# A change to a kernel

A Trainium2 kernel in Tile. Each change is traced through the code before it is run; then its result is given, and at the end why.

## The inputs

From the reference program:

~~~python
kernel_name = 'mk_metaformer_d2_conv_nchw128_67af74'
~~~

The reference program's inputs, by name, type and shape:

~~~text
x: float32 [4, 128, 128, 128]
L0_conv_w_off: float32 [18, 128, 3, 3]
L0_conv_w_conv: float32 [128, 128, 3, 3]
L0_ffn_router_w: float32 [128, 8]
L0_ffn_router_b: float32 [8]
L0_ffn_expert_w: float32 [8, 128, 128]
L0_ffn_expert_b: float32 [8, 128]
L1_conv_alphas: float32 [128, 128]
L1_conv_betas: float32 [128, 128]
L1_ffn_gate_w: float32 [64, 128]
L1_ffn_gate_b: float32 [64]
L1_ffn_weight1: float32 [64, 129, 512]
L1_ffn_weight2: float32 [64, 513, 128]
~~~

## The kernel

This version passes the check below. Parts that the changes do not touch are left out, as marked.

~~~python
from contextlib import ExitStack
import concourse.bass as bass
import concourse.tile as tile
from concourse import mybir
from concourse.masks import make_identity
from concourse._compat import with_exitstack
F32 = mybir.dt.float32
I32 = mybir.dt.int32
U32 = mybir.dt.uint32
AF = mybir.ActivationFunctionType
ALU = mybir.AluOpType
AX = mybir.AxisListType
PSUM = bass.MemoryType.PSUM
DRAM = bass.MemoryType.DRAM
P = 128
NB = 4
NTOK = P * P
E0 = 8
E1 = 64
HID = 512
NJ = HID // P
TOPK = 8
TAPS = 9
EPS_C = 1e-6
EPS_T = 1e-5
RB = 8
# ... lines 27 to 37 stand in the diff
    def __getattr__(self, name):
        issue = getattr(self.engine, name)
        def issued(*args, **kwargs):
            return self.tc.keep_in_program_order(issue(*args, **kwargs))
        return issued
class Engines:
    def __init__(self, tc):
        nc = tc.nc
# ... lines 46 to 51 stand in the diff
        y, z = 1 + 2 * g, 126 - 2 * g
        groups.append(([y, y + 1, z, z + 1], [3, 2, 1, 0], [(0, y, 2), (2, z, 2)]))
    groups.append(([63, 64, 65, 0], [2, 1, 0, 3], [(0, 63, 3), (3, 0, 1)]))
    return groups
@with_exitstack
def metaformer_kernel(
    ctx: ExitStack,
    tc: tile.TileContext,
    x: bass.AP,
    w_off: bass.AP,
    w_conv: bass.AP,
    router_w: bass.AP,
    router_b: bass.AP,
    expert_w: bass.AP,
    expert_b: bass.AP,
    alphas: bass.AP,
    gate_w: bass.AP,
    gate_b: bass.AP,
    weight1: bass.AP,
    weight2: bass.AP,
    out: bass.AP,
):
    nc = tc.nc
    out_cm = out.rearrange("b c h w -> b c (h w)")
    const = ctx.enter_context(tc.tile_pool(name="const", bufs=1))
    dram = ctx.enter_context(tc.tile_pool(name="dram", bufs=1, space=DRAM))
    ident = const.tile([P, P], F32, name="ident")
    make_identity(nc, ident)
    eps_c = const.tile([P, 1], F32, name="eps_c")
    nc.vector.memset(eps_c, EPS_C)
    eps_t = const.tile([P, 1], F32, name="eps_t")
    nc.vector.memset(eps_t, EPS_T)
    x2_d = dram.tile([NB * NTOK, P], F32, name="x2_d")
    log_d = [dram.tile([2 * E1, NTOK], F32, name=f"log_d{p}") for p in range(NB // 2)]
    def rstd_of(pool, mv, n, eps, tag):
        r = pool.tile([P, n], F32, name=f"{tag}_rs", tag=f"{tag}_rs")
        nc.scalar.activation(r, mv[:, :, 1], AF.Sqrt, bias=eps)
        nc.vector.reciprocal(r, r)
        return r
    def layernorm(pool, src, dst, n, eps, tag):
        st = pool.tile([P, n, 6], F32, name=f"{tag}_st", tag=f"{tag}_st")
        mv = pool.tile([P, n, 2], F32, name=f"{tag}_mv", tag=f"{tag}_mv")
        for i in range(n):
            nc.vector.bn_stats(st[:, i, :], src(i))
            nc.vector.bn_aggr(mv[:, i, :], st[:, i, :])
        r = rstd_of(pool, mv, n, eps, tag)
        nb = pool.tile([P, n], F32, name=f"{tag}_nb", tag=f"{tag}_nb")
        nc.vector.scalar_tensor_tensor(nb, mv[:, :, 0], -1.0, r, ALU.mult, ALU.mult)
        for i in range(n):
            nc.scalar.activation(
                dst(i), src(i), AF.Identity, bias=nb[:, i : i + 1], scale=r[:, i : i + 1]
            )
    with ExitStack() as main:
        wts = main.enter_context(tc.tile_pool(name="wts", bufs=1))
# ... lines 106 to 120 stand in the diff
                self.table = tabs.tile([TW * TC, 2 * P], F32, name=f"table{b}", tag="table")
# ... lines 122 to 131 stand in the diff
                    out=self.xc[t], in_=x[self.b, :, t * RB : (t + 1) * RB, :]
                )
            def border(self):
                eng.sync.dma_start(
                    out=self.grid[0:P, 0 : TC : TC - 1, :],
                    in_=zeros.rearrange("p (j e) -> p j e", j=2),
                )
                eng.sync.dma_start(
                    out=self.grid[P:TW, 0 : TC : TC - 1, :],
                    in_=zeros[0:1].rearrange("p (j e) -> p j e", j=2),
                )
        first = Image(0)
        first.load(0)
        first.load(1)
        woff_sb = wts.tile([P, TAPS, 32], F32, name="woff_sb")
        nc.vector.memset(woff_sb, 0.0)
        nc.sync.dma_start(out=woff_sb[:, :, 0 : 2 * TAPS], in_=w_off)
        wconv_sb = wts.tile([P, TAPS, P], F32, name="wconv_sb")
        nc.sync.dma_start(out=wconv_sb, in_=w_conv)
        rw_sb = wts.tile([P, E0], F32, name="rw_sb")
        nc.sync.dma_start(out=rw_sb, in_=router_w)
        rb_bc = wts.tile([P, E0], F32, name="rb_bc")
        nc.sync.dma_start(out=rb_bc, in_=router_b.unsqueeze(0).to_broadcast([P, E0]))
        ew_sb = wts.tile([P, E0, P], F32, name="ew_sb")
        nc.sync.dma_start(out=ew_sb, in_=expert_w.rearrange("e d c -> d e c"))
        eb_sb = wts.tile([4 * E0, 4, P], F32, name="eb_sb")
        nc.vector.memset(eb_sb, 0.0)
        for s in range(4):
            nc.sync.dma_start(out=eb_sb[s * E0 : (s + 1) * E0, s, :], in_=expert_b)
# ... lines 161 to 167 left out
        nc.sync.dma_start(out=gb_sb, in_=gate_b.unsqueeze(1))
        flip = wts.tile([P, P], F32, name="flip")
        nc.gpsimd.memset(flip, 0.0)
        for base in (0, -P):
            nc.gpsimd.affine_select(
                out=flip,
                in_=flip,
                compare_op=ALU.not_equal,
                fill=1.0,
                base=base,
                pattern=[[1, P]],
                channel_multiplier=1,
            )
        by_i = wts.tile([P, CB, 3, 3], I32, name="by_i")
        nc.gpsimd.iota(by_i, pattern=[[1, CB], [1, 3], [0, 3]], base=0, channel_multiplier=0)
        by = wts.tile([P, CB, TAPS], F32, name="by")
        nc.vector.tensor_copy(by, by_i.rearrange("p y a b -> p y (a b)"))
        bx_i = wts.tile([P, 3, 3], I32, name="bx_i")
        nc.gpsimd.iota(bx_i, pattern=[[0, 3], [1, 3]], base=0, channel_multiplier=1)
        bx = wts.tile([P, TAPS], F32, name="bx")
        nc.vector.tensor_copy(bx, bx_i.rearrange("p a b -> p (a b)"))
        e_i = wts.tile([P, E0], I32, name="e_i")
        nc.gpsimd.iota(e_i, pattern=[[1, E0]], base=0, channel_multiplier=0)
        e_f = wts.tile([P, E0], F32, name="e_f")
        nc.vector.tensor_copy(e_f, e_i)
        def stats_tile(pool, n, tag):
            return pool.tile([P, n, 2], F32, name=f"{tag}_mv", tag=f"{tag}_mv")
        def stats(pool, src, mv, tag):
            st = pool.tile([P, 6], F32, name=f"{tag}_st", tag=f"{tag}_st")
            eng.vector.bn_stats(st, src)
            eng.vector.bn_aggr(mv, st)
# ... lines 199 to 205 stand in the diff
            return r, nb
        def normalise(src, dst, n, rn):
            r, nb = rn
            for i in range(n):
                eng.scalar.activation(
                    dst(i), src(i), AF.Identity, bias=nb[:, i : i + 1], scale=r[:, i : i + 1]
                )
        def transposes(src, n, by=None):
            tr = bank([P, n, P], "tr")
            for i in range(n):
                if by is None:
                    eng.tensor.transpose(tr[:, i, :], src(i), ident)
                else:
                    eng.tensor.matmul(
# ... lines 220 to 226 stand in the diff
            if t == 0:
                eng.vector.memset(xp[:, 0:2, :], 0.0)
                eng.vector.memset(ent[:, 0, :], 0.0)
            if last:
                eng.vector.memset(xp[:, 2:3, :], 0.0)
                eng.vector.memset(ent[:, 1, :], 0.0)
            else:
                eng.vector.memset(xp[:, 2:, 0 : P + 2 : P + 1], 0.0)
                if t == 0 and 0 not in im.xc:
                    im.load(0)
# ... lines 237 to 274 stand in the diff
            )
# ... lines 276 to 304 stand in the diff
            for a, z in ((y0, cut), (cut, y1)):
                if z > a:
                    c = a // CB
                    if c not in im.off:
                        im.off[c] = pa.tile(
                            [P, CB, 2 * TAPS], F32, name=f"off{im.b}_{c}", tag="off"
                        )
                    i = a - (i0 - 1)
                    eng.vector.tensor_copy(
# ... lines 314 to 321 stand in the diff
            up = pt.tile([P, CB, TAPS], F32, name=f"up{which}", tag="up")
            w = pt.tile([P, 2, CB, TAPS], F32, name=f"w{which}", tag=f"w{which}")
# ... lines 324 to 337 stand in the diff
            off = im.off.pop(q).rearrange("p y (k d) -> p y k d", d=2)
            py = pt.tile([P, CB, TAPS], F32, name="py", tag="py")
            eng.vector.scalar_tensor_tensor(
                py, by, float(q * CB), off[:, :, :, 0], ALU.add, ALU.add
            )
            px = pt.tile([P, CB, TAPS], F32, name="px", tag="px")
# ... lines 344 to 350 stand in the diff
            eng.vector.tensor_copy(im.index[:, rows, :], xlo)
            im.weight[q] = pw.tile(
                [P, CB, TAPS, 4], F32, name=f"weight{im.b}_{q}", tag="weight", bufs=3 * P // CB // 2
# ... lines 354 to 378 stand in the diff
                self.rows, self.minus, self.runs = rows, minus, runs
            def begin(self):
# ... lines 381 to 437 stand in the diff
                            stop=(v == 3),
# ... lines 439 to 480 stand in the diff
            i8 = pb.tile([P, 4, E0], U32, name="i8", tag="i8")
            for s in range(4):
                eng.vector.max(out=m8[:, s, :], in_=lg[:, s, :])
# ... lines 484 to 498 stand in the diff
                oh.rearrange("p s j e -> p (s j) e"),
                e_f.unsqueeze(1).to_broadcast([P, 8, E0]),
# ... lines 501 to 506 stand in the diff
                share.rearrange("p s j -> p (s j)").unsqueeze(2).to_broadcast([P, 8, E0]),
                ALU.mult,
# ... lines 509 to 541 stand in the diff
                        pe[:, e, :],
                        gate[:, s, 4 * h + e : 4 * h + e + 1],
                        x1[:, s, :],
# ... lines 545 to 598 stand in the diff
                    out=log_d[b // 2][h : h + E1, y * P : (y + n) * P],
                    in_=lq[:, s : s + n, :].rearrange("p s c -> p (s c)"),
# ... lines 601 to 670 stand in the diff
    inv_sum = []
    poolT = keep.tile([P, E1, NB], F32, name="poolT")
    with ExitStack() as top:
        big = top.enter_context(tc.tile_pool(name="big", bufs=1))
        sm = top.enter_context(tc.tile_pool(name="sm", bufs=1))
        p_k = top.enter_context(tc.tile_pool(name="p_k", bufs=2, space=PSUM))
        for p in range(NB // 2):
            lo = keep.tile([P, NTOK], F32, name=f"chosen{p}")
            for h in range(4):
                c = slice(h * NTOK // 4, (h + 1) * NTOK // 4)
                nc.sync.dma_start(out=lo[:, c], in_=log_d[p][:, c])
            m8 = sm.tile([P, TOPK], F32, name="km8", tag="km8")
            nc.vector.max(out=m8, in_=lo)
            i8 = sm.tile([P, TOPK], U32, name="ki8", tag="ki8")
            nc.vector.max_index(out=i8, in_max=m8, in_values=lo)
            rest = big.tile([P, NTOK], F32, name="rest", tag="rest")
            nc.vector.match_replace(
                out=rest, in_to_replace=m8, in_values=lo, imm_value=LOWEST
            )
            nc.vector.tensor_tensor(rest, rest, lo, ALU.not_equal)
            nmax = sm.tile([P, 1], F32, name="nmax", tag="nmax")
            nc.vector.tensor_scalar(nmax, m8[:, 0:1], -1.0, None, ALU.mult)
            tot = sm.tile([P, 1], F32, name="tot", tag="tot")
            nc.scalar.activation(lo, lo, AF.Exp, bias=nmax, accum_out=tot)
            nc.vector.tensor_tensor(lo, lo, rest, ALU.mult)
            inv = keep.tile([P, 1], F32, name=f"inv{p}")
            nc.vector.reciprocal(inv, tot)
            chosen.append(lo)
            inv_sum.append(inv)
            val = sm.tile([P, TOPK], F32, name="val", tag="val")
            nc.scalar.activation(val, m8, AF.Exp, bias=nmax)
            nc.vector.tensor_scalar(val, val, inv, None, ALU.mult)
            base = sm.tile([P, 1], F32, name="base", tag="base")
            for h in range(2):
                nc.vector.memset(base[h * E1 : (h + 1) * E1], float((2 * p + h) * NTOK))
            fi = sm.tile([P, TOPK], F32, name="fi", tag="fi")
            nc.vector.tensor_copy(fi, i8)
            nc.vector.tensor_scalar(fi, fi, base, None, ALU.add)
# ... lines 709 to 711 left out
            for k in range(TOPK):
                nc.gpsimd.indirect_dma_start(
                    out=tok[:, k, :],
                    out_offset=None,
                    in_=x2_d,
                    in_offset=bass.IndirectOffsetOnAxis(ap=gi[:, k : k + 1], axis=0),
                )
            layernorm(sm, lambda i: tok[:, i, :], lambda i: tok[:, i, :], TOPK, eps_t, "k")
            nc.vector.tensor_tensor(
                tok, tok, val.unsqueeze(2).to_broadcast([P, TOPK, P]), ALU.mult
            )
            pooled = sm.tile([P, P], F32, name="pooled", tag="pooled")
            nc.vector.tensor_reduce(pooled, tok.rearrange("p k c -> p c k"), AX.X, ALU.add)
            pk = p_k.tile([P, 2, E1], F32, name="pk", tag="pk")
            nc.tensor.transpose(pk.rearrange("p b e -> p (b e)"), pooled, ident)
            nc.scalar.copy(
                poolT[:, :, 2 * p : 2 * p + 2], pk.rearrange("p b e -> p e b")
            )
    outT = keep.tile([P, NB, E1], F32, name="outT")
    with ExitStack() as ffn:
        wp = ffn.enter_context(tc.tile_pool(name="wp", bufs=2))
        fp = ffn.enter_context(tc.tile_pool(name="fp", bufs=1))
        p_h = ffn.enter_context(tc.tile_pool(name="p_h", bufs=2, space=PSUM))
        p_o = ffn.enter_context(tc.tile_pool(name="p_o", bufs=1, space=PSUM))
        p_b = ffn.enter_context(tc.tile_pool(name="p_b", bufs=2, space=PSUM))
# ... lines 737 to 741 left out
        for j in range(NJ):
            pbt = p_b.tile([P, E1], F32, name="pbt", tag="pbt")
            nc.tensor.transpose(pbt, b1[:, j * P : (j + 1) * P], ident[:E1, :E1])
# ... lines 745 to 747 left out
        nc.tensor.transpose(pbt, b2, ident[:E1, :E1])
        nc.vector.tensor_copy(b2T, pbt)
        EC = 4
        po = p_o.tile([P, E1, NB], F32, name="po2", tag="po2")
        for c in range(E1 // EC):
            ce = slice(c * EC, (c + 1) * EC)
# ... lines 754 to 761 left out
            ph = p_h.tile([P, EC, NJ, NB], F32, name="ph", tag="ph")
# ... lines 763 to 771 left out
            hb = wp.tile([P, EC * NJ, NB], F32, name="hb", tag="hb")
            nc.vector.tensor_tensor(
# ... lines 774 to 777 left out
                .unsqueeze(2)
                .to_broadcast([P, EC * NJ, NB]),
                ALU.add,
            )
            nc.scalar.activation(hb, hb, AF.Gelu)
            for e in range(EC):
                for j in range(NJ):
                    nc.tensor.matmul(
                        po[:, c * EC + e, :],
# ... lines 787 to 791 left out
        nc.vector.tensor_tensor(
            outT.rearrange("p b e -> p e b"),
            po,
            b2T.unsqueeze(2).to_broadcast([P, E1, NB]),
            ALU.add,
        )
    with ExitStack() as fin:
        fi = fin.enter_context(tc.tile_pool(name="fin", bufs=3))
        fo = fin.enter_context(tc.tile_pool(name="fo", bufs=1))
        p_f = fin.enter_context(tc.tile_pool(name="p_f", bufs=4, space=PSUM))
        for p in range(NB // 2):
            px = p_f.tile([P, P], F32, name="px2", tag="pf")
            nc.tensor.transpose(
                px, outT[:, 2 * p : 2 * p + 2, :].rearrange("p b e -> p (b e)"), ident
            )
            for h in range(2):
# ... lines 808 to 810 left out
                part = slice(h * E1, (h + 1) * E1)
                nc.vector.tensor_scalar(
                    mine[part], px[part], inv_sum[p][part], None, ALU.mult
                )
                for t in range(P // RB):
                    xt = fi.tile([P, RB, P], F32, name="xt", tag="xt")
                    r0 = b * NTOK + t * RB * P
                    nc.sync.dma_start(
                        out=xt,
                        in_=x2_d[r0 : r0 + RB * P, :].rearrange("(y x) c -> x y c", x=P),
                    )
                    ob = fi.tile([P, RB, P], F32, name="ob", tag="ob")
                    for g in range(RB // 4):
                        c0 = (t * RB + 4 * g) * P
# ... lines 825 to 832 left out
                        for i in range(4):
                            nc.tensor.matmul(
                                pf[:, i, :],
                                lhsT=xt[:, 4 * g + i, :],
                                rhs=ident,
# ... lines 838 to 842 left out
                        else:
                            nc.scalar.copy(ob[:, 4 * g : 4 * g + 4, :], pf)
                    nc.scalar.dma_start(
                        out=out_cm[b, :, t * RB * P : (t + 1) * RB * P],
                        in_=ob.rearrange("p y x -> p (y x)"),
                    )
def kernel(**inputs):
    import numpy as np
    import concourse.bacc as bacc
    from concourse.bass_utils import run_bass_kernel_spmd
    w_off = inputs["L0_conv_w_off"].transpose(1, 2, 3, 0).reshape(P, TAPS, 2 * TAPS)
    w_conv = inputs["L0_conv_w_conv"].transpose(1, 2, 3, 0).reshape(P, TAPS, P)
# ... lines 855 to 870 left out
    for name, a in given.items():
        a = np.ascontiguousarray(a)
        arrays[f"in_{name}"] = a
        args.append(
            nc.dram_tensor(
                f"in_{name}", a.shape, mybir.dt.from_np(a.dtype), kind="ExternalInput"
            ).ap()
        )
    args.append(nc.dram_tensor("out_0", (NB, P, P, P), F32, kind="ExternalOutput").ap())
# ... lines 880 to 883 left out
~~~

## The check

Each version is built for the chip and then run in the instruction-level simulator with its race detector on. The run must end, and the outputs must be finite and agree with the reference within bounds. A version can fail by a data race, a semaphore race, a deadlock, NaN or inf, wrong values, a read of memory that it has not written, or a refusal by the build. The simulator fills memory that was never written with NaN and refuses most reads of bytes that still belong to an earlier tile. Tile gives a tile its slot at its first write; tiles of one tag take their slots in the order in which the code first writes them, while other ready work may be reordered; a deadlock over slots is found when the kernel is built.

## Change 1, to the kernel above

~~~diff
--- before.py
+++ after.py
@@ -27,11 +27,12 @@
 CB = 16
 TW = P + 1
 TC = P + 2
-SPARE = 12
+AHEAD = 9
+FILLS = 3
+BLOCK = 56
 LOWEST = -3.0e38
-HALFWAY = "halfway"
+FILL = "fill"
 DONE = "done"
-PIECES = 229
 class InOrder:
     def __init__(self, tc, engine):
         self.tc, self.engine = tc, engine
@@ -46,6 +47,32 @@
         self.tensor, self.vector = InOrder(tc, nc.tensor), InOrder(tc, nc.vector)
         self.scalar, self.gpsimd = InOrder(tc, nc.scalar), InOrder(tc, nc.gpsimd)
         self.sync = InOrder(tc, nc.sync)
+class Turns:
+    def __init__(self):
+        self.slot = 0
+        self.hop = 1
+        self.jobs = []
+    def start(self, job):
+        self.jobs.append([job, self.slot, False])
+    def resume(self, one):
+        what = next(one[0], DONE)
+        if what is DONE:
+            self.jobs.remove(one)
+            return False
+        one[2] = what is FILL
+        one[1] = self.slot + (0 if one[2] else what)
+        return True
+    def steps(self):
+        for one in self.jobs[:]:
+            while one[1] <= self.slot and not one[2]:
+                if not self.resume(one):
+                    break
+    def fills(self, room):
+        for one in self.jobs[:]:
+            while one[2] and room > 0:
+                room -= 1
+                if not self.resume(one):
+                    break
 def row_groups():
     groups = []
     for g in range(31):
@@ -106,15 +133,17 @@
         pa = main.enter_context(tc.tile_pool(name="pa", bufs=2))
         pt = main.enter_context(tc.tile_pool(name="pt", bufs=1))
         pw = main.enter_context(tc.tile_pool(name="pw", bufs=2))
-        pg = main.enter_context(tc.tile_pool(name="pg", bufs=3))
+        pg = main.enter_context(tc.tile_pool(name="pg", bufs=AHEAD))
         pb = main.enter_context(tc.tile_pool(name="pb", bufs=2))
-        p_x = main.enter_context(tc.tile_pool(name="p_x", bufs=4, space=PSUM))
-        p_t = main.enter_context(tc.tile_pool(name="p_t", bufs=3, space=PSUM))
-        p_cv = main.enter_context(tc.tile_pool(name="p_cv", bufs=1, space=PSUM))
+        p_x = main.enter_context(tc.tile_pool(name="p_x", bufs=2 * FILLS, space=PSUM))
+        p_s = main.enter_context(tc.tile_pool(name="p_s", bufs=1, space=PSUM))
         tabs = main.enter_context(tc.tile_pool(name="tabs", bufs=2, space=DRAM))
         def bank(shape, name):
             return p_x.tile(shape, F32, name=name, tag="bank")
         eng = Engines(tc)
+        turns = Turns()
+        sums = p_s.tile([P, 4, P], F32, name="sums")
+        small = p_s.tile([P, 4, P], F32, name="small")
         class Image:
             def __init__(self, b):
                 self.b = b
@@ -122,10 +151,11 @@
                 self.grid = self.table.rearrange("(i j) e -> i j e", j=TC)
                 self.index = pw.tile([P, P, TAPS], I32, name=f"index{b}", tag="index")
                 self.weight = {}
-                self.xp = None
-                self.ent = None
                 self.off = {}
                 self.xc = {}
+                self.tails = {}
+                self.normed = 0
+                self.done = 0
             def load(self, t):
                 self.xc[t] = pa.tile([P, RB, P], F32, name="xc", tag="xc")
                 eng.sync.dma_start(
@@ -199,7 +229,7 @@
         def scales(pool, mv, n, eps, tag):
             r = pool.tile([P, n], F32, name=f"{tag}_rs", tag=f"{tag}_rs")
             eng.scalar.activation(r, mv[:, :, 1], AF.Sqrt, bias=eps)
-            yield
+            yield 1
             eng.vector.reciprocal(r, r)
             nb = pool.tile([P, n], F32, name=f"{tag}_nb", tag=f"{tag}_nb")
             eng.vector.scalar_tensor_tensor(nb, mv[:, :, 0], -1.0, r, ALU.mult, ALU.mult)
@@ -220,7 +250,9 @@
                         tr[:, i, :], lhsT=src(i), rhs=by, is_transpose=True, start=True, stop=True
                     )
             return tr
-        def block(im, t, together):
+        def block(im, t):
+            while im.done < t - 1:
+                yield 1
             last = t == P // RB
             xp = pa.tile([P, RB + 2, P + 2], F32, name=f"xp{im.b}_{t}", tag="xp")
             ent = pa.tile([P, RB + 1, P], F32, name=f"ent{im.b}_{t}", tag="ent")
@@ -237,38 +269,47 @@
                 xc = im.xc.pop(t)
                 if (t + 1) * RB < P and t + 1 not in im.xc:
                     im.load(t + 1)
+            im.tails[t] = (ent[:, RB, :], xp[:, RB : RB + 2, :])
+            halves = []
             def half(h):
+                yield FILL
                 tr = transposes(lambda i: xc[:, 4 * h + i, :], 4)
-                yield
+                yield turns.hop
+                raw = pa.tile([P, 4, P], F32, name="raw", tag="raw")
+                eng.scalar.copy(raw, tr)
+                yield 1
                 mv = stats_tile(pa, 4, "a")
                 for i in range(4):
-                    stats(pa, tr[:, i, :], mv[:, i, :], "a")
+                    stats(pa, raw[:, i, :], mv[:, i, :], "a")
+                    if i == 1 and turns.hop > 1:
+                        yield 1
+                yield 1
                 rn = yield from scales(pa, mv, 4, eps_c, "a")
-                yield
-                normalise(lambda i: tr[:, i, :], lambda i: ent[:, 1 + 4 * h + i, :], 4, rn)
-                yield
+                yield 1
+                normalise(lambda i: raw[:, i, :], lambda i: ent[:, 1 + 4 * h + i, :], 4, rn)
+                yield 1
+                yield FILL
                 tr = transposes(lambda i: ent[:, 1 + 4 * h + i, :], 4)
-                yield
+                yield turns.hop
                 eng.scalar.copy(xp[:, 2 + 4 * h : 6 + 4 * h, 1 : P + 1], tr)
+                halves.append(h)
             if not last:
-                yield
-                if together:
-                    pair = [half(0), half(1)]
-                    while pair:
-                        pair = [one for one in pair if next(one, DONE) is not DONE]
-                        if pair:
-                            yield
-                else:
-                    yield from half(0)
-                    yield from half(1)
+                yield 1
+                turns.start(half(0))
+                yield turns.hop
+                turns.start(half(1))
+                while len(halves) < 2:
+                    yield 1
+            while im.normed < t:
+                yield 1
             if t > 0:
-                eng.scalar.copy(ent[:, 0, :], im.ent)
-                eng.scalar.copy(xp[:, 0:2, :], im.xp[:, RB : RB + 2, :])
-            im.xp = xp
+                before = im.tails.pop(t - 1)
+                eng.scalar.copy(ent[:, 0, :], before[0])
+                eng.scalar.copy(xp[:, 0:2, :], before[1])
+            im.normed = t + 1
             n = 1 if last else RB
             i0 = t * RB
-            im.ent = ent[:, RB, :]
-            yield
+            yield 1
             pairs = ent[:, 0:2, :].rearrange("p i c -> p (i c)").unsqueeze(1)
             pairs = bass.AP(
                 pairs.tensor, pairs.offset, [pairs.ap[0], [P, n], [1, 2 * P]]
@@ -276,29 +317,34 @@
             eng.sync.dma_start(
                 out=im.grid[i0 : i0 + n, 1 : P + 1, :].rearrange("i x e -> x i e"), in_=pairs
             )
-            yield HALFWAY
+            while im.done < t:
+                yield 1
             m = 1 if last else 2
-            po = bank([P, 2, P], "po")
-            for k in range(TAPS):
-                for j in range(1 if last else 4):
-                    y = j + k // 3
-                    eng.tensor.matmul(
-                        po[32 * j : 32 * j + 32, 0:m, :],
-                        lhsT=woff_sb[:, k, :],
-                        rhs=xp[:, y : y + 4 * m - 3 : 4, k % 3 : k % 3 + P],
-                        start=(k == 0),
-                        stop=(k == TAPS - 1),
-                    )
-                if k % 3 == 2:
-                    yield
             q = 32 if last else P
             os = pa.tile([P, 2, P], F32, name="os", tag="os")
-            eng.scalar.copy(os[0:q, 0:m, :], po[0:q, 0:m, :])
-            yield
+            for i in range(m):
+                po = small[:, 1, :]
+                for k in range(TAPS):
+                    for j in range(1 if last else 4):
+                        y = j + k // 3 + 4 * i
+                        eng.tensor.matmul(
+                            po[32 * j : 32 * j + 32, :],
+                            lhsT=woff_sb[:, k, :],
+                            rhs=xp[:, y, k % 3 : k % 3 + P],
+                            start=(k == 0),
+                            stop=(k == TAPS - 1),
+                        )
+                    if k % 3 == 2 and k + 1 < TAPS and turns.hop > 1:
+                        yield 1
+                yield turns.hop
+                eng.scalar.copy(os[0:q, i, :], po[0:q, :])
+            im.done = t + 1
+            yield 1
+            yield FILL
             tr = bank([P, 2, P], "tr")
             for i in range(m):
                 eng.tensor.transpose(tr[:, i, 0:q], os[0:q, i, :], ident[0:q, 0:q])
-            yield
+            yield turns.hop
             o = tr.rearrange("p i (j o) -> p (i j) o", o=32)
             y0, y1 = max(i0 - 1, 0), i0 - 1 + n
             cut = min(y1, (y0 // CB + 1) * CB)
@@ -314,8 +360,9 @@
                         im.off[c][:, a % CB : a % CB + z - a, :], o[:, i : i + z - a, 0 : 2 * TAPS]
                     )
             if y1 % CB == 0 or (y0 // CB) != (y1 - 1) // CB:
-                yield
+                yield 1
                 yield from positions(im, y0 // CB)
+            im.left -= 1
         def axis_of(pos, which):
             lo = pt.tile([P, CB, TAPS], F32, name=f"lo{which}", tag=f"lo{which}")
             li = pt.tile([P, CB, TAPS], I32, name=f"li{which}", tag="li")
@@ -324,14 +371,14 @@
             eng.vector.tensor_scalar(pos, pos, 0.0, float(TW), ALU.max, ALU.min)
             eng.vector.tensor_copy(li, pos)
             eng.vector.tensor_copy(lo, li)
-            yield
+            yield 1
             eng.vector.tensor_tensor(up, lo, pos, ALU.is_gt)
             eng.vector.tensor_tensor(lo, lo, up, ALU.subtract)
             eng.vector.tensor_scalar(lo, lo, float(TW - 1), None, ALU.min)
-            yield
+            yield 1
             eng.vector.tensor_tensor(w[:, 1], pos, lo, ALU.subtract)
             eng.vector.tensor_scalar(w[:, 0], w[:, 1], -1.0, 1.0, ALU.mult, ALU.add)
-            yield
+            yield 1
             return lo, w
         def positions(im, q):
             rows = slice(q * CB, (q + 1) * CB)
@@ -344,7 +391,7 @@
             eng.vector.tensor_tensor(
                 px, off[:, :, :, 1], bx.unsqueeze(1).to_broadcast([P, CB, TAPS]), ALU.add
             )
-            yield
+            yield 1
             ylo, wy = yield from axis_of(py, "y")
             xlo, wx = yield from axis_of(px, "x")
             eng.vector.scalar_tensor_tensor(xlo, ylo, float(TC), xlo, ALU.mult, ALU.add)
@@ -354,25 +401,17 @@
             )
             for s in range(4):
                 if s % 2 == 0:
-                    yield
+                    yield 1
                 eng.vector.tensor_tensor(
                     im.weight[q][:, :, :, s], wy[:, s % 2], wx[:, s // 2], ALU.mult
                 )
-        def table_of(im, together):
-            under_way = []
+        def table_of(im, pitch):
+            base = turns.slot
+            im.left = P // RB + 1
             for t in range(P // RB + 1):
-                under_way.append(block(im, t, together))
-                halfway = False
-                while not halfway:
-                    for one in list(under_way):
-                        try:
-                            halfway = next(one) == HALFWAY or halfway
-                        except StopIteration:
-                            under_way.remove(one)
-                    yield
-            for one in under_way:
-                for _ in one:
-                    yield
+                while turns.slot < base + int(t * pitch):
+                    yield 1
+                turns.start(block(im, t))
         class Group:
             def __init__(self, im, rows, minus, runs):
                 self.im, self.b = im, im.b
@@ -381,57 +420,64 @@
                 self.xg = pb.tile([P, 4, P], F32, name="xg", tag="xg")
                 for s, y, n in self.runs:
                     eng.sync.dma_start(out=self.xg[:, s : s + n, :], in_=x[self.b, :, y : y + n, :])
-            def sums(self):
-                self.pc = p_cv.tile([P, 4, P], F32, name="pc", tag="pc")
-                self.x1 = pb.tile([P, 4, P], F32, name="x1", tag="x1", bufs=6)
-                self.mv = stats_tile(pb, 4, "b")
+            def pair(self, h):
+                yield turns.hop
+                if h == 0:
+                    self.x1 = pb.tile([P, 4, P], F32, name="x1", tag="x1", bufs=7)
+                    self.mv = stats_tile(pb, 4, "b")
+                eng.scalar.copy(self.x1[:, 2 * h : 2 * h + 2, :], sums[:, 2 * h : 2 * h + 2, :])
+                for s in (2 * h, 2 * h + 1):
+                    yield 1
+                    stats(pb, self.x1[:, s, :], self.mv[:, s, :], "b")
+                if h == 1:
+                    yield 1
+                    turns.start(mixed(self))
         class Row:
             def __init__(self, group, s):
                 self.group, self.s = group, s
                 self.y = group.rows[s]
-            def gather(self):
-                self.g = pg.tile([P, TAPS, 4, P], F32, name="g", tag="g")
-                for k in range(TAPS):
-                    eng.gpsimd.indirect_dma_start(
-                        out=self.g[:, k].rearrange("p s c -> p (s c)"),
-                        out_offset=None,
-                        in_=self.group.im.table,
-                        in_offset=bass.IndirectOffsetOnAxis(
-                            ap=self.group.im.index[:, self.y, k : k + 1], axis=0
-                        ),
-                    )
+            def weights(self):
+                c = 4 * TAPS * (self.s % 3)
+                self.w = small[:, 0, c : c + 4 * TAPS]
+                w = self.group.im.weight[self.y // CB]
+                eng.scalar.copy(self.w, w[:, self.y % CB].rearrange("p k s -> p (k s)"))
         class Chunk:
             def __init__(self, row, k0):
                 self.row, self.k0 = row, k0
                 self.shared = k0 > 0
-            def weights(self):
-                self.tr = p_t.tile([P, 4, P], F32, name="trg", tag="trg")
-                w, y = self.row.group.im.weight[self.row.y // CB], self.row.y
+            def gather(self):
+                self.g = pg.tile([P, 3, 4, P], F32, name="g", tag="g")
+                for i in range(3):
+                    k = self.k0 + i
+                    eng.gpsimd.indirect_dma_start(
+                        out=self.g[:, i].rearrange("p s c -> p (s c)"),
+                        out_offset=None,
+                        in_=self.row.group.im.table,
+                        in_offset=bass.IndirectOffsetOnAxis(
+                            ap=self.row.group.im.index[:, self.row.y, k : k + 1], axis=0
+                        ),
+                    )
+            def weighted(self):
                 n = 2 if self.shared else 3
-                self.w = self.tr[:, 3, 0 : 4 * n]
-                eng.scalar.copy(
-                    self.w,
-                    w[:, y % CB, self.k0 : self.k0 + n, :].rearrange("p k s -> p (k s)"),
-                )
-            def weighted(self):
-                k = slice(self.k0, self.k0 + (2 if self.shared else 3))
-                gf = self.row.g[:, k].rearrange("p k s c -> p (k s) c")
+                gf = self.g[:, 0:n].rearrange("p k s c -> p (k s) c")
+                w = self.row.w[:, 4 * self.k0 : 4 * (self.k0 + n)]
                 eng.vector.tensor_tensor(
-                    gf, gf, self.w.unsqueeze(2).to_broadcast(list(gf.shape)), ALU.mult
+                    gf, gf, w.unsqueeze(2).to_broadcast(list(gf.shape)), ALU.mult
                 )
             def weighted_too(self):
-                g, y = self.row.g[:, self.k0 + 2], self.row.y
+                g, y = self.g[:, 2], self.row.y
                 w = self.row.group.im.weight[y // CB]
                 for v in range(4):
                     eng.scalar.activation(
                         g[:, v, :], g[:, v, :], AF.Copy, scale=w[:, y % CB, self.k0 + 2, v : v + 1]
                     )
             def summed(self):
+                self.tr = bank([P, 3, P], "trg")
                 for i in range(3):
                     for v in range(4):
                         eng.tensor.matmul(
                             self.tr[:, i, :],
-                            lhsT=self.row.g[:, self.k0 + i, v, :],
+                            lhsT=self.g[:, i, v, :],
                             rhs=ident,
                             is_transpose=True,
                             start=(v == 0),
@@ -439,42 +485,44 @@
                         )
             def moved(self):
                 self.sT = pb.tile([P, 3, P], F32, name="sT", tag="sT", bufs=3)
-                eng.scalar.copy(self.sT, self.tr[:, 0:3, :])
+                eng.scalar.copy(self.sT, self.tr)
             def convolved(self):
                 group, s = self.row.group, self.row.s
-                pc = group.pc[:, s, :]
                 if self.k0 == 0:
-                    eng.tensor.matmul(pc, lhsT=group.xg[:, s, :], rhs=ident, start=True, stop=False)
+                    eng.tensor.matmul(
+                        sums[:, s, :],
+                        lhsT=group.xg[:, s, :],
+                        rhs=ident,
+                        start=True,
+                        stop=False,
+                    )
                 for i in range(3):
                     eng.tensor.matmul(
-                        pc,
+                        sums[:, s, :],
                         lhsT=self.sT[:, i, :],
                         rhs=wconv_sb[:, self.k0 + i, :],
                         start=False,
                         stop=(self.k0 + i == TAPS - 1),
                     )
-            def kept(self):
-                group, s = self.row.group, self.row.s
-                eng.scalar.copy(group.x1[:, s, :], group.pc[:, s, :])
-            def measured(self):
-                group, s = self.row.group, self.row.s
-                stats(pb, group.x1[:, s, :], group.mv[:, s, :], "b")
+                if self.k0 + 3 == TAPS and s % 2 == 1:
+                    turns.start(group.pair(s // 2))
         def mixed(group):
             b, x1, minus, runs = group.b, group.x1, group.minus, group.runs
             rn = yield from scales(pb, group.mv, 4, eps_t, "b")
-            yield
+            yield 1
             tn = pb.tile([P, 4, P], F32, name="tn", tag="tn")
             normalise(lambda i: x1[:, i, :], lambda i: tn[:, i, :], 4, rn)
-            yield
+            yield 1
+            yield FILL
             tr = transposes(lambda i: tn[:, i, :], 4)
-            yield
+            yield turns.hop
             tnT = pb.tile([P, 4, P], F32, name="tnT", tag="tnT", bufs=3)
             eng.scalar.copy(tnT, tr)
-            yield
-            pl = bank([P, 4, E0], "pl")
+            yield 1
+            pl = small[:, 2, 0 : 4 * E0].rearrange("p (s e) -> p s e", e=E0)
             for s in range(4):
                 eng.tensor.matmul(pl[:, s, :], lhsT=tnT[:, s, :], rhs=rw_sb, start=True, stop=True)
-            yield
+            yield turns.hop
             lg = pb.tile([P, 4, E0], F32, name="lg", tag="lg")
             eng.vector.tensor_tensor(lg, pl, rb_bc.unsqueeze(1).to_broadcast([P, 4, E0]), ALU.add)
             m8 = pb.tile([P, 4, E0], F32, name="m8", tag="m8")
@@ -484,15 +532,15 @@
             share = pb.tile([P, 4, 2], F32, name="share", tag="share")
             e2 = pb.tile([P, 4], F32, name="e2", tag="e2")
             eng.vector.tensor_tensor(e2, m8[:, :, 1], m8[:, :, 0], ALU.subtract)
+            yield 1
             eng.scalar.activation(e2, e2, AF.Exp)
-            yield
             for s in range(4):
                 eng.vector.max_index(out=i8[:, s, :], in_max=m8[:, s, :], in_values=lg[:, s, :])
             ix = pb.tile([P, 4, 2], F32, name="ix", tag="ix")
             eng.vector.tensor_copy(ix, i8[:, :, 0:2])
+            yield 1
             eng.vector.tensor_scalar(share[:, :, 0], e2, 1.0, None, ALU.add)
             eng.vector.reciprocal(share[:, :, 0], share[:, :, 0])
-            yield
             eng.vector.tensor_tensor(share[:, :, 1], e2, share[:, :, 0], ALU.mult)
             oh = pb.tile([P, 4, 2, E0], F32, name="oh", tag="oh")
             eng.vector.tensor_tensor(
@@ -501,6 +549,7 @@
                 ix.rearrange("p s j -> p (s j)").unsqueeze(2).to_broadcast([P, 8, E0]),
                 ALU.is_equal,
             )
+            yield 1
             eng.vector.tensor_tensor(
                 oh.rearrange("p s j e -> p (s j) e"),
                 oh.rearrange("p s j e -> p (s j) e"),
@@ -509,33 +558,39 @@
             )
             gate = pb.tile([P, 4, E0], F32, name="gate", tag="gate")
             eng.vector.tensor_tensor(gate, oh[:, :, 0, :], oh[:, :, 1, :], ALU.add)
-            yield
-            pg_t = bank([4 * E0, P], "pg_t")
+            yield 1
+            pg_t = small[0 : 4 * E0, 3, :]
             eng.tensor.transpose(pg_t, gate.rearrange("p s e -> p (s e)"), ident)
-            yield
+            yield turns.hop
             gT = pb.tile([4 * E0, P], F32, name="gT", tag="gT")
             eng.scalar.copy(gT, pg_t)
-            yield
-            pbias = bank([P, 4, P], "pbias")
-            eng.tensor.matmul(pbias, lhsT=gT, rhs=eb_sb, start=True, stop=True)
-            yield
-            eng.vector.tensor_tensor(x1, x1, pbias, ALU.add)
-            def expert_half(n):
-                pe = bank([P, 4, P], "pe")
-                h = n % 2
-                eng.tensor.matmul(
-                    pe,
-                    lhsT=tnT[:, n // 2, :],
-                    rhs=ew_sb[:, 4 * h : 4 * h + 4, :],
-                    start=True,
-                    stop=True,
-                )
-                return pe
+            yield 1
+            filled = []
+            def experts():
+                for n in range(9):
+                    yield FILL
+                    pe = bank([P, 4, P], "pe")
+                    h = (n - 1) % 2
+                    eng.tensor.matmul(
+                        pe,
+                        lhsT=tnT[:, (n - 1) // 2, :] if n else gT,
+                        rhs=ew_sb[:, 4 * h : 4 * h + 4, :] if n else eb_sb,
+                        start=True,
+                        stop=True,
+                    )
+                    filled.append((turns.slot + turns.hop, pe))
+                    yield 1
+            turns.start(experts())
             mv = stats_tile(pb, 4, "c")
-            pe = expert_half(0)
-            for n in range(8):
-                yield
-                s, h = n // 2, n % 2
+            for n in range(9):
+                yield 1
+                while not filled or filled[0][0] > turns.slot:
+                    yield 1
+                pe = filled.pop(0)[1]
+                if n == 0:
+                    eng.vector.tensor_tensor(x1, x1, pe, ALU.add)
+                    continue
+                s, h = (n - 1) // 2, (n - 1) % 2
                 for e in range(4):
                     eng.vector.scalar_tensor_tensor(
                         x1[:, s, :],
@@ -545,54 +600,59 @@
                         ALU.mult,
                         ALU.add,
                     )
-                pe = expert_half(n + 1) if n < 7 else None
                 if h == 1:
                     stats(pb, x1[:, s, :], mv[:, s, :], "c")
+            yield 1
             rn = yield from scales(pb, mv, 4, eps_c, "c")
-            yield
+            yield 1
             xn1 = pb.tile([P, 4, P], F32, name="xn1", tag="xn1")
             normalise(lambda i: x1[:, i, :], lambda i: xn1[:, i, :], 4, rn)
-            yield
+            yield 1
+            yield FILL
             tr = transposes(lambda i: xn1[:, i, :], 4, by=flip)
-            yield
+            yield turns.hop
             xfT = pb.tile([P, 4, P], F32, name="xfT", tag="xfT")
             eng.scalar.copy(xfT, tr)
-            yield
+            yield 1
+            yield FILL
             ps = bank([P, 4, P], "ps")
             for s in range(4):
                 eng.tensor.matmul(
                     ps[:, s, :], lhsT=xfT[:, minus[s], :], rhs=aT_sb, start=True, stop=True
                 )
-            yield
+            yield turns.hop
             x2 = pb.tile([P, 4, P], F32, name="x2", tag="x2", bufs=3)
             eng.vector.tensor_tensor(x2, ps, x1, ALU.add)
             mv = stats_tile(pb, 4, "d")
             for s in range(4):
-                if s == 2:
-                    yield
+                if s % 2 == 0:
+                    yield 1
                 stats(pb, x2[:, s, :], mv[:, s, :], "d")
+            yield 1
             rn = yield from scales(pb, mv, 4, eps_t, "d")
-            yield
             for s, y, n in runs:
                 r0 = b * NTOK + y * P
                 eng.sync.dma_start(
                     out=x2_d[r0 : r0 + n * P, :].rearrange("(y x) c -> x y c", x=P),
                     in_=x2[:, s : s + n, :],
                 )
+            yield 1
             tn2 = pb.tile([P, 4, P], F32, name="tn2", tag="tn")
             normalise(lambda i: x2[:, i, :], lambda i: tn2[:, i, :], 4, rn)
-            yield
+            yield 1
+            yield FILL
             tr = transposes(lambda i: tn2[:, i, :], 4)
-            yield
+            yield turns.hop
             tn2T = pb.tile([P, 4, P], F32, name="tn2T", tag="tn2T")
             eng.scalar.copy(tn2T, tr)
-            yield
+            yield 1
+            yield FILL
             pq = bank([E1, 4, P], "pq")
             eng.tensor.matmul(pq, lhsT=gwT_sb, rhs=tn2T, start=True, stop=True)
-            yield
+            yield turns.hop
             lq = pb.tile([E1, 4, P], F32, name="lq", tag="lq")
             eng.scalar.activation(lq, pq, AF.Identity, bias=gb_sb)
-            yield
+            yield 1
             h = (b % 2) * E1
             for s, y, n in runs:
                 eng.sync.dma_start(
@@ -601,70 +661,58 @@
                 )
         groups = row_groups()
         slots = len(groups) * 12
+        total = NB * slots
+        images = {0: first}
         first.border()
-        for _ in table_of(first, together=True):
-            pass
-        images = [first]
-        rows = []
-        for b in range(NB):
-            for rows_of, minus, runs in groups:
-                rows.append((b, rows_of, minus, runs))
-        under_way = []
-        chunks = []
-        def grown():
-            for b, rows_of, minus, runs in rows:
-                group = Group(images[b], rows_of, minus, runs)
-                group.begin()
-                for s in range(4):
-                    row = Row(group, s)
-                    row.gather()
-                    for k0 in range(0, TAPS, 3):
-                        yield Chunk(row, k0)
-        source = grown()
-        ahead = [next(source)]
-        past = [None] * 6
-        n = 0
-        total = NB * slots
-        pieces = None
-        done = 0
-        while n < total or any(past) or under_way:
+        turns.start(table_of(first, pitch=5))
+        while turns.jobs:
+            turns.steps()
+            turns.fills(2 * FILLS)
+            turns.slot += 1
+        def in_turn():
+            for b in range(NB):
+                for rows_of, minus, runs in groups:
+                    if b in images and images[b].left:
+                        raise ValueError("a table is late")
+                    group = Group(images[b], rows_of, minus, runs)
+                    group.begin()
+                    for s in range(4):
+                        row = Row(group, s)
+                        for k0 in range(0, TAPS, 3):
+                            chunk = Chunk(row, k0)
+                            chunk.gather()
+                            yield chunk
+        source = in_turn()
+        chunk = [next(source) for _ in range(AHEAD)]
+        turns.hop = 2
+        start = turns.slot + 2
+        chunk[0].row.weights()
+        n = -1
+        while n < total + 3 or turns.jobs:
+            turns.slot = start + n
             b, k = divmod(n, slots)
-            if k == 0 and b + 1 < NB and n < total:
-                images.append(Image(b + 1))
+            if k == 0 and b + 1 < NB:
+                images[b + 1] = Image(b + 1)
                 images[b + 1].border()
-                pieces, done = table_of(images[b + 1], together=False), 0
-            if pieces is not None and n < total:
-                while pieces is not None and done * (slots - SPARE) < PIECES * (k + 1):
-                    done += 1
-                    if next(pieces, DONE) is DONE:
-                        pieces = None
-            coming = ahead.pop(0) if n < total else None
+                pitch = (slots - AHEAD - BLOCK) / (P // RB)
+                turns.start(table_of(images[b + 1], pitch))
             if n + 1 < total:
-                ahead.append(next(source))
-            past = [coming] + past[:5]
-            weighted, summed, moved, convolved, kept, measured = past
-            if weighted is not None:
-                weighted.weights()
-                weighted.weighted()
-            if summed is not None:
-                summed.summed()
-            if moved is not None:
-                moved.moved()
-            if kept is not None and kept.k0 + 3 == TAPS:
-                kept.kept()
-            if weighted is not None and weighted.shared:
-                weighted.weighted_too()
-            if measured is not None and measured.k0 + 3 == TAPS:
-                measured.measured()
-                if measured.row.s == 3:
-                    under_way.append(mixed(measured.row.group))
-            for one in list(under_way):
-                if next(one, DONE) is DONE:
-                    under_way.remove(one)
-            if convolved is not None:
-                if convolved.k0 == 0 and convolved.row.s == 0:
-                    convolved.row.group.sums()
-                convolved.convolved()
+                chunk[n + 1].weighted()
+            if 0 <= n - 2 < total:
+                chunk[n - 2].moved()
+            turns.steps()
+            if n + 3 < total and (n + 3) % 3 == 0 and n >= 0:
+                chunk[n + 3].row.weights()
+            if n + 1 < total and chunk[n + 1].shared:
+                chunk[n + 1].weighted_too()
+            if 0 <= n < total:
+                chunk[n].summed()
+            turns.fills(FILLS - 1)
+            if 0 <= n - 2 < total:
+                chunk[n - 2].convolved()
+                chunk[n - 2] = None
+            if 0 <= n and len(chunk) < total:
+                chunk.append(next(source))
             n += 1
     keep = ctx.enter_context(tc.tile_pool(name="keep", bufs=1))
     chosen = []
~~~

### Trace

1. Hunks in order.
 - Constants: `AHEAD`, `FILLS`, `BLOCK`, `FILL`.
 - New class `Turns`: a list of jobs, each with a due slot or a wait for a fill.
 - Pools: `pg` becomes 9 deep, `p_x` 6 banks, `p_s` holds `sums` and `small` (one bank each).
 - `Image`: gains `tails`, `normed`, `done`.
 - `scales`, `axis_of`, `positions`: yields carry counts.
 - `block`: waits on `im.done` and `im.normed`, starts two `half` jobs, and uses a new SBUF tag `raw`; `po` moves to `small[:, 1, :]`.
 - `table_of`: starts blocks at a pitch.
 - `Group.pair`: copies `sums` to `x1` (7 bufs).
 - `Row.weights`: writes `small[:, 0, c:c+36]`.
 - `Chunk`: gathers 3 taps and uses a `bank` tile for `trg`.
 - `mixed`: `pl` in `small[:, 2]`, `pg_t` in `small[:, 3]`, and a separate `experts` job.
 - Driver: a prologue for image 0 with `hop` 1, then the loop over n.

2. PSUM space: 6 + 1 + 1 = 8 banks, exactly the 8 the Trainium skill gives per partition. `g` was 9·4·128·4 = 18432 B × 3 = 55296 B. It is now 6144 B × 9 = 55296 B, unchanged. `raw` adds 4096 B and `x1` adds 2048 B; some `wts` lines are left out, so the SBUF total cannot be formed. Three regions of 36 floats need 108 columns of the 128 in `small[:, 0]`, which fits.

3. Operand legality. `weighted` has `gf` in SBUF and `w` in PSUM, so only one PSUM input. `weights` writes fp32 to PSUM from ScalarE. The expert bias matmul has `gT` [32,128] against `eb_sb` [32,4,128], 512 columns. All are legal.

4. Ring `g`: iteration n appends chunk n+9, whose slot belonged to chunk n. `chunk[n].summed()`, the last reader, is issued earlier in the same iteration. Bank ring: each main slot allocates `trg` plus at most `FILLS - 1` = 2 fills, and each is read two slots later by `moved()` or `steps()`, before the next allocation. 3·2 = 6, so this closes.

5. `sums`: row 0 of the next group starts at n = 12G+14, and `pair(0)` copied rows 0 and 1 at 12G+10. Row 2 restarts at 12G+20, and `pair(1)` copies at 12G+16. Only one row accumulates at a time, so a `start=True` clearing the bank's bits harms no open sum. Closed.

6. Prologue trips by hand: `hop` is 1, pitch 5, `fills(6)`. Can a block take a new `xp` while the old one is still needed? A job started during `steps()` first runs in the next slot.
 - Block 0: first runs at slot 1. It starts its halves at 2 and 3, and the later half ends at 11. The block sees both at 12 (`normed = 1`), issues `po` at 13 and 14, and sets `done = 1` at 15.
 - Block 1: first runs at 6, reaches its tail copies at 17, issues `po` at 18 and 19, and sets `done = 2` at 20.
 - Block 2: started at 10, held by `while im.done < t - 1` until slot 15, when block 0 (earlier in the job list) sets `done = 1`.
 - Block 3: started at 15, held until slot 20, when block 1 sets `done = 2`.

7. Block 2's first write, `eng.vector.memset(xp[:, 2:, 0 : P + 2 : P + 1], 0.0)` at slot 15, needs the slot of `xp0_0`. That tile is last read by block 1's `eng.scalar.copy(xp[:, 0:2, :], before[1])` at slot 17. The vector work of block 1 that this copy needs ended at 13, so that copy needs nothing queued behind the memset. This trip escapes.

8. Block 3 at slot 20 does the same memset on `xp0_3`. Tag `xp` has two slots (`pa` is `bufs=2`), held by `xp0_1` and `xp0_2`. Its slot must come from `xp0_1`. Who still reads `xp0_1`? `im.tails[t] = (ent[:, RB, :], xp[:, RB : RB + 2, :])` hands its last two rows to block 2, which reads them only after `while len(halves) < 2`.

9. Block 2's halves: the block runs at 15, so half 0 is started at 16 and half 1 at 17. Half 0 is filled at 17, copies `raw` at 18, does stats at 19, Sqrt at 20, reciprocal at 21, normalise at 22. Half 1 is one slot later, with its stats at 20. The job list places block 3 (appended at 15) ahead of both halves, so block 3's memset precedes half 1's stats and both reciprocals in VectorE's code order. Block 2 reads `xp0_1` at slot 26.

10. Does anything break the cycle? The memset waits for `xp0_1` to be released. The release waits for block 2's tail copy on ScalarE. That copy follows block 2's normalise activations in ScalarE's order, and they need `r` and `nb` from VectorE instructions behind the memset. Both streams go through `eng.`, whose wrapper returns `self.tc.keep_in_program_order(issue(*args, **kwargs))`, so the scheduler may not lift the stats or the copy over their predecessors. The Trainium skill also gives VectorE and ScalarE strict FIFO queues. The guard on `done` covers `xp0_1`'s `po` matmuls (slots 18 and 19) but not the tail read. `normed` orders only the copies among themselves and does not hold back the next block's memset. The cycle stands, and `ent`, with the same two slots, is caught alike.

11. The main phase has a pitch of (384−9−56)/16 = 19.9. A block's tail copy comes about 16 slots after its start is issued, so the next block's memset normally follows it. The cycle belongs to the prologue.

12. `Row.weights` uses `c = 4 * TAPS * (self.s % 3)`, so row 3 and the next group's row 0 share columns 0–35. Row 0 of group 1 (chunk 12) is written at n = 9. Chunk 11, row 3's last, is weighted at n = 10 and reads columns 24–31 of that region. It therefore gets the next row's weights for taps 6 and 7. This is a second fault, finite wrong values in every fourth row, but it needs a run.

13. `small` also shares one bank among `po`, `pl` and `pg_t`. `po` stays open over yields in the main phase, and the skill says a `first_mm` matmul clears the whole bank's bits in its quadrants. A `pl` or `pg_t` issued between two `po` segments would drop a partial sum. With no fill delay, a block issued at phase 3 of 12 has its first `po` segment at phase 8, where `pg_t` also falls, later in the job list. This is a possible third fault, again only at run time.

14. Ranking: the wait cycle over the `xp` slots at block 3 of image 0 is fixed by the code order and is found when the kernel is built. The weight overwrite and the cleared bits would appear only in a run. The forecast is a deadlock at build, with wrong values behind it if the order were looser than the wrapper's name says.

Verdict before the run: it deadlocks (chance of passing: 2 in 100).

### Result

The version deadlocked.

~~~text
DeadlockException: Deadlock detected!
Tile xp0_3_494 (needed by I-496, InstMemset from kernel.py::42) is waiting for a slot of tag 'xp' of pool 'pa' (bufs=2); all of that tag's slots are held by xp0_1_200, xp0_2_373.
If the tiles on a line above must be live at the same time, raise bufs= for their tag or give some of them another tag.
  line 928, in kernel: with tile.TileContext(nc) as tc:
~~~

## Trying a fix

Steps 8 to 10 found it: `xp0_3_494`, wanted by memset I-496, needs the slot of `xp0_1_200`, while `xp0_2_373` holds the other of `bufs=2`. The start guard must also await `im.normed`. Steps 12 and 13's overwritten weights and split `po` sums are mended too.

~~~diff
--- before.py
+++ after.py
@@ -252,5 +252,5 @@
             return tr
         def block(im, t):
-            while im.done < t - 1:
+            while im.done < t - 1 or im.normed < t:
                 yield 1
             last = t == P // RB
@@ -335,6 +335,4 @@
                             stop=(k == TAPS - 1),
                         )
-                    if k % 3 == 2 and k + 1 < TAPS and turns.hop > 1:
-                        yield 1
                 yield turns.hop
                 eng.scalar.copy(os[0:q, i, :], po[0:q, :])
@@ -438,5 +436,5 @@
                 self.y = group.rows[s]
             def weights(self):
-                c = 4 * TAPS * (self.s % 3)
+                c = 4 * TAPS * (self.s % 2)
                 self.w = small[:, 0, c : c + 4 * TAPS]
                 w = self.group.im.weight[self.y // CB]
~~~

Block t now starts after block t-1's tail copy, so both readers of `xp` and `ent` two blocks back precede the memset. Prologue starts become 11 slots apart. Alternating weight regions leave two slots between last read and rewrite, and each `po` sum is issued unbroken. No memory is added. Remaining risks are fill delays beyond the 19.9 pitch raising "a table is late", and another hidden ring; the recounted rings close, so passing is likelier than not. Chance of passing: 77 in 100.

The patched version passed the check.

The pass confirms that the patched build completes and its values agree; the patched version was not run on a chip. The guard cures the ring, but gives up pitch 5 and the overlap of neighbouring blocks' halves. "must also await `im.normed`" is too strong: by the same slot count a third `xp` buffer, if SBUF has room, would also break this cycle; it was not run. "both readers" fits `xp`; `ent` has more. No run tested the `small` hunks alone; unsplitting `po` drops its interleaving.

## Why change 1 failed

The first write that takes a tile's slot waits for the last borrowed read of that tile, so the read must not depend on anything held in order behind that write. Step 7's memset also precedes the borrowed read and escapes, because that read needs no later VectorE work; block 3's memset has both of block 2's reciprocals behind it. `im.done` counts the owner's `po` work and says nothing of the neighbour that still reads `im.tails`. The old kernel was protected by `HALFWAY`: `table_of` created the next block only after the newest had passed its tail copies.

On a chip. The build stops while the instructions are being ordered, so no program exists and nothing reaches a chip.

The trace in hindsight. The forecast was right, and steps 8 to 10 decided it; slots 15, 20 and 26 recount correctly.

Step 10 is false in "`ent`, with the same two slots, is caught alike": block 3 does not memset `ent`. Its first write is the normalise at slot 27, after block 2's tail copy at 26.

Step 12's "every fourth row" has one exception: the last group has no successor. Otherwise its overwrite recounts. Step 13's clash also recounts at phase 8, from the block at offset 39. The failing build never reached either, and the patched version passed with both places changed, so no run shows either fault by itself. Step 10 takes `keep_in_program_order` at its name; its body is not printed.

To carry over. When a rescheduled pipeline lends part of a pooled tile to the next stage, check that the borrower's read can finish without any instruction held in order behind the first write that reuses the slot. It is enough, though not required, that the read and all it needs come before that write in code order. A gate on the owner's own finish does not cover that read.
